# Attention tail reworked: row normalisation moved from VectorE to ScalarE and GpSimd, a four-deep output ring, and small tiles packed into shared SBUF

A Trainium2 kernel in raw Bass, reviewed for correctness before it was run.

## The reference

~~~python
import numpy as np
import jax
import jax.numpy as jnp
def _softmax(x, axis=-1):
    return jax.nn.softmax(x, axis=axis)
def _gelu(x):
    return jax.nn.gelu(x, approximate=True)
def _silu(x):
    return jax.nn.silu(x)
def _sigmoid(x):
    return jax.nn.sigmoid(x)
def _layernorm(x, axis=-1, eps=1e-05):
    m = jnp.mean(x, axis=axis, keepdims=True)
    v = jnp.var(x, axis=axis, keepdims=True)
    return (x - m) / jnp.sqrt(v + eps)
def _scatter_add(tgt, idx, src, axis=0):
    return tgt.at[idx].add(src)
def _segment_sum(src, seg, n):
    return jax.ops.segment_sum(src, seg, n)
kernel_name = 'mk_prb_d1_jaxref_r4_e87aea'
def setup_inputs(seed: int=0):
    np.random.seed(seed)
    _w = jnp.asarray
    def _L0_attn_setup():
        import jax, jax.numpy as jnp
        import numpy as np
        B, S, D = (2, 512, 256)
        H = 16
        DK = 256
        DV = 256
        EPS = 1e-05
        key = jax.random.key(seed)
        k1, k2, k3, k4 = jax.random.split(key, 4)
        x = jax.random.normal(k1, (B, S, D), dtype=jnp.float32)
        Wq = jax.random.normal(k2, (DK, D), dtype=jnp.float32) * 0.02
        Wk = jax.random.normal(k3, (DK, D), dtype=jnp.float32) * 0.02
        Wv = jax.random.normal(k4, (DV, D), dtype=jnp.float32) * 0.02
        return {'x': x, 'Wq': Wq, 'Wk': Wk, 'Wv': Wv}
    _L0_attn_in = _L0_attn_setup()
    def _L0_ffn_setup():
        import jax, jax.numpy as jnp
        import numpy as np
        D_MODEL = 256
        HIDDEN = 1024
        NUM_EXPERTS = 8
        TOP_K = 2
        key = jax.random.key(seed)
        k_x, k_g, k_in, k_out = jax.random.split(key, 4)
        bound_in = 1.0 / HIDDEN
        bound_out = 1.0 / D_MODEL
        x = jax.random.normal(k_x, (2, 512, D_MODEL), dtype=jnp.float32)
        w_gate = jax.random.uniform(k_g, (NUM_EXPERTS, D_MODEL), dtype=jnp.float32, minval=-D_MODEL ** (-0.5), maxval=D_MODEL ** (-0.5))
        w_in = jax.random.uniform(k_in, (NUM_EXPERTS, HIDDEN, D_MODEL), dtype=jnp.float32, minval=-bound_in, maxval=bound_in)
        w_out = jax.random.uniform(k_out, (NUM_EXPERTS, D_MODEL, HIDDEN), dtype=jnp.float32, minval=-bound_out, maxval=bound_out)
        return {'x': x, 'w_gate': w_gate, 'w_in': w_in, 'w_out': w_out}
    _L0_ffn_in = _L0_ffn_setup()
    _d = {'L0_attn_x': _L0_attn_in['x'], 'L0_attn_Wq': _L0_attn_in['Wq'], 'L0_attn_Wk': _L0_attn_in['Wk'], 'L0_attn_Wv': _L0_attn_in['Wv'], 'L0_ffn_w_gate': _L0_ffn_in['w_gate'], 'L0_ffn_w_in': _L0_ffn_in['w_in'], 'L0_ffn_w_out': _L0_ffn_in['w_out']}
    _x0 = _d['L0_attn_x']
    _d['L0_attn_x'] = jax.random.normal(jax.random.fold_in(jax.random.key(seed), 1), (4, 1024, 256), dtype=_x0.dtype)
    del _x0
    return _d
def reference(L0_attn_x, L0_attn_Wq, L0_attn_Wk, L0_attn_Wv, L0_ffn_w_gate, L0_ffn_w_in, L0_ffn_w_out):
    def _L0_attn_ref(x, Wq, Wk, Wv):
        import jax, jax.numpy as jnp
        import numpy as np
        B, S, D = (2, 512, 256)
        H = 16
        DK = 256
        DV = 256
        EPS = 1e-05
        b, s, d = x.shape
        dkh = DK // H
        dvh = DV // H
        Q = (x @ Wq.T).reshape(H, b, s, dkh)
        K = (x @ Wk.T).reshape(H, b, s, dkh)
        V = (x @ Wv.T).reshape(H, b, s, dvh)
        scores = jnp.einsum('hbqd,hbkd->hbqk', Q, K)
        atten = jax.nn.softmax(scores, axis=-1)
        out = jnp.einsum('hbqk,hbkd->hbqd', atten, V).reshape(b, s, -1)
        y = out + x
        mu = jnp.mean(y, axis=(1, 2), keepdims=True)
        var = jnp.var(y, axis=(1, 2), keepdims=True)
        return (y - mu) / jnp.sqrt(var + EPS)
    def _L0_ffn_ref(x, w_gate, w_in, w_out):
        import jax, jax.numpy as jnp
        import numpy as np
        D_MODEL = 256
        HIDDEN = 1024
        NUM_EXPERTS = 8
        TOP_K = 2
        B, S, D = x.shape
        E = w_in.shape[0]
        xt = x.reshape(-1, D)
        logits = (xt @ w_gate.T).astype(jnp.float32)
        top_logits, top_idx = jax.lax.top_k(logits, TOP_K)
        top_gates = jax.nn.softmax(top_logits, axis=-1).astype(x.dtype)
        gates = (jax.nn.one_hot(top_idx, E, dtype=x.dtype) * top_gates[..., None]).sum(axis=1)
        y = jnp.zeros_like(xt)
        for e in range(E):
            h = xt @ w_in[e].T
            y = y + gates[:, e:e + 1] * (h @ w_out[e].T)
        return y.reshape(B, S, D)
    x = L0_attn_x
    xn = _layernorm(x, axis=-1)
    x = x + _L0_attn_ref(xn, L0_attn_Wq, L0_attn_Wk, L0_attn_Wv) + _L0_ffn_ref(xn, L0_ffn_w_gate, L0_ffn_w_in, L0_ffn_w_out)
    return x
_drawn_inputs = setup_inputs
def setup_inputs(seed=0):
    import zlib
    import numpy as np
    out = dict(_drawn_inputs(seed))
    spreads = {}
    factors = {'L0_attn_Wq': 8.0,
     'L0_attn_Wk': 8.0,
     'L0_attn_Wv': 8.0,
     'L0_ffn_w_gate': 22.411,
     'L0_ffn_w_in': 8.0,
     'L0_ffn_w_out': 8.0}
    for name, (base, spread) in spreads.items():
        noise = np.random.default_rng([zlib.crc32(name.encode()), seed]).standard_normal(out[name].shape)
        drawn = base * np.exp(spread * noise) if base else spread * noise
        out[name] = jnp.asarray(drawn.astype(out[name].dtype))
    for name, factor in factors.items():
        out[name] = (out[name] * factor).astype(out[name].dtype)
    return out
~~~

## The kernel before

This version passed the check below.

Parts that the change does not touch are left out, as marked.

~~~python
import concourse.bass as bass
from concourse import mybir
from contextlib import ExitStack
FP32 = mybir.dt.float32
FP32R = mybir.dt.float32r
BF16 = mybir.dt.bfloat16
ALU = mybir.AluOpType
ACT = mybir.ActivationFunctionType
AX = mybir.AxisListType
P = 128
EPS = 1e-5
BIG = 3e38
def attention_and_experts(nc, x, wq_t, wk_t, wv_t, wg_t, w_in, w_out_t, out):
    BATCH, S, D = x.shape
    T = BATCH * S
    NT = T // P
    KT = D // P
    HEADS = 16
    DH = D // HEADS
    NB = HEADS * BATCH
    TB = T // NB
    G = D // DH
    POS = TB * G
    NKT = POS // P
    HALF = POS // 2
    TC = 4
    CH = TC * P
    NC = T // CH
    BC = CH // TB
    E, HID, _ = w_in.shape
    HU = HID // 2 // P
    VW = DH + 1
    TERMS = 3
    FR = DH * TERMS
    SR = FR + 2
    ROWS = P // 2
    SLOTS = 4
    TPB = NT // BATCH
    EARLY = BATCH - 1
    LAG = 2
    AHEAD = 8
    PAIR = 2
    SETS = 3
    BY_VECTOR = E // 4
    x_v = x.rearrange("a (t p) d -> p (a t) d", p=P)
    out_v = out.rearrange("a (t p) d -> p (a t) d", p=P)
    qk_d = nc.dram_tensor("qk_d", [G, 2, 2, DH, T], FP32, kind="Internal").ap()
    feat_d = nc.dram_tensor("feat_d", [NB, 2, 2, DH, POS], FP32, kind="Internal").ap()
    v_d = nc.dram_tensor("v_d", [T, 2, NKT * VW], FP32, kind="Internal").ap()
    ctx = ExitStack()
    with ctx:
        def sb(name, shape, dt=FP32):
            return ctx.enter_context(nc.sbuf_tensor(name, shape, dt))
        def sem(name, n=None):
            if n is None:
                return ctx.enter_context(nc.semaphore(name))
            return [ctx.enter_context(nc.semaphore(f"{name}{i}")) for i in range(n)]
# ... lines 58 to 60 left out
        mtl = sb("mtl", [P, KT, E, D], FP32R)
        wqkh = sb("wqkh", [P, 2, KT, D], FP32R)
        wqkl = sb("wqkl", [P, 2, KT, D], FP32R)
        wvgh = sb("wvgh", [P, KT, D + E], FP32R)
        wvgl = sb("wvgl", [P, KT, D + E], FP32R)
        ident = sb("ident", [P, P])
        onesm = sb("onesm", [P, P])
        xth = sb("xth", [P, SETS, KT, CH], FP32R)
        xtl = sb("xtl", [P, SETS, KT, CH], FP32R)
        stage = sb("stage", [P, 2, 2 * KT, CH])
        wqk = stage[:, 1, 0:2].rearrange("p k t -> p (k t)").rearrange("p (f k d) -> p f k d", f=2, k=KT)
        wvg = stage[:, 1, 2:4].rearrange("p k t -> p (k t)")[:, 0:KT * (D + E)].rearrange("p (k o) -> p k o", k=KT)
        vstage = sb("vstage", [P, TC, 2, NKT, VW])
# ... lines 74 to 76 left out
        var = sb("var", [P, TC])
        veps = sb("veps", [P, TC])
        rstd = sb("rstd", [P, TC])
        mhalf = sb("mhalf", [P, 8])
        epst = sb("epst", [P, 8])
        zero = sb("zero", [P, 8])
        lg = sb("lg", [P, NT, E])
        rank = sb("rank", [P, E])
        picks = sb("picks", [P, 4, NT, E])
        eq, oh1, oh2, lm = (picks[:, i] for i in range(4))
        gates = sb("gates", [P, NT, E])
        top1 = sb("top1", [P, NT])
        top2 = sb("top2", [P, NT])
        first = sb("first", [P, NT])
        gap = sb("gap", [P, NT])
        ex = sb("ex", [P, NT])
        gs = sb("gs", [P, NT])
        g1 = sb("g1", [P, NT])
        g2 = sb("g2", [P, NT])
        wp = sb("wp", [P, 4, POS])
        scaled_by = wp[:, 0:2, :].rearrange("p s (e d) -> p s e d", d=D)
        vsum = wp[:, 2, 0:2 * D].rearrange("p (s d) -> p s d", s=2)
        late_scaled = stage[:, 0].rearrange("p k t -> p (k t)").rearrange("p (s e d) -> p s e d", s=2, d=D)
        late_vsum = stage[:, 1, 0].rearrange("p (s d) -> p s d", s=2)
        outs = [stage[:, i // 2, 2 * (i % 2):2 * (i % 2) + 2].rearrange("p k (t d) -> p (k t) d", d=D) for i in range(4)]
# ... lines 102 to 107 left out
        WS = len(win)
        vb = sb("vb", [P, 2, NKT, VW])
        weights = [picks[:].rearrange("p i t e -> p (i t e)"), vstage[:].rearrange("p t o k v -> p (t o k v)")[:, 0:POS]]
        weights += [wp[:, i, :] for i in (3, 0, 1, 2)]
        negm = sb("negm", [P, 2, NKT])
        mpart = sb("mpart", [P, 2, 2, NKT], FP32R)
        ot = sb("ot", [P, 6, 2, TB])
        rden = sb("rden", [P, 4, 4])
        att = sb("att", [P, D])
        ystat = sb("ystat", [P, NT, 6])
        bmv = sb("bmv", [P, BATCH, 2])
        dev2 = sb("dev2", [P, BATCH])
        bmean = sb("bmean", [P, BATCH, 2])
        bvar = sb("bvar", [P, BATCH])
        brstd = sb("brstd", [P, BATCH])
        bshift = sb("bshift", [P, BATCH])
        ps = ctx.enter_context(nc.psum_tensor("ps", [P, 8, 512], FP32))
        XT_BANK = (0, 1)
        PROJECT_BANK = (2, 3)
        M_BANK = ((4, 5), (6, 7))
        MAX_BANK = (0, 2)
        ST_BANK = (4, 5, 7)
        Y_BANK = (4, 5, 7, 6)
        PV_BANK = 6
        MEAN_BANK = (1, 3)
# ... lines 133 to 175 left out
        turn_ready = sem("turn_ready")
        turn_done = sem("turn_done")
        msplit = sem("msplit")
        mt_ready = sem("mt_ready")
        mrow_in = sem("mrow_in", SLOTS)
        rden_done = sem("rden_done")
        y_done = sem("y_done")
        ystat_done = sem("ystat_done")
        fin_d = sem("fin_d")
        fin_pe = sem("fin_pe")
        fin_pool = sem("fin_pool")
        zd_done = sem("zd_done")
        z_done = sem("z_done")
        o_done = sem("o_done")
        o_out = sem("o_out", 4)
# ... lines 191 to 201 left out
                    max_turn[n + 2, qt] = next_turn()
                if n == 0 and qt == 2:
                    first_turn[1] = next_turn()
                if qt == 2 * LAG - 1 and n % 2 == 1 and n > 1:
                    row_turn[(n - 3) // 2] = next_turn()
        row_turn[NB // 2 - 1] = next_turn()
        def sums_of(t):
            late = t >= NT - 2 * TC
            return (late_scaled if late else scaled_by)[:, t % 2], (late_vsum if late else vsum)[:, t % 2]
        def y_bank_of(t, j):
            return Y_BANK[j] if t < NT - 1 else PV_BANK
        def feature_loads(n):
            for half in range(2):
# ... lines 215 to 220 left out
                yield kf, slice(first + 2 * DH, first + FR), slice(0, HALF), feat_d[n, 1, 0, :, keys]
        def value_loads(n, par):
            for o in range(2):
                yield (vb[o * TB:(o + 1) * TB, par].rearrange("p k v -> p (k v)"),
# ... lines 225 to 229 left out
        def _(sp):
            def load_x(c):
                sp.dma_start(acc[:, TC * c:TC * (c + 1), :], x_v[:, TC * c:TC * (c + 1), :]).then_inc(x_in[c], 16)
            def load_weights(e, s):
                i = 2 * e + s
                slot, earlier = i % WS, i - WS
                if earlier >= 0:
                    sp.wait_ge(*((m_ready, KT * (earlier // 2 + 1)) if earlier % 2 else (half_done, earlier // 2 + 1)))
                rows = slice(e * HID + s * HU * P, e * HID + (s + 1) * HU * P)
                for half, w in ((win, w_in), (wout, w_out_t)):
                    sp.dma_start(half[slot], w.rearrange("e h d -> (e h) d")[rows, :]
                                 .rearrange("(p h) d -> p h d", h=HU)).then_inc(w_in_s[slot], 16)
            def qk_out(c):
                for o in range(2 * KT):
                    for half, done in enumerate((qk_hi, qk_lo)):
                        sp.wait_ge(done, 4 * c + o + 1)
                        sp.dma_start(qk_d[o % 2 * G // 2:(o % 2 + 1) * G // 2, o // 2, half, :, c * CH:(c + 1) * CH],
                                     stage[:, half, o, :]).then_inc(qk_stored, 16)
            def regroup(n):
                c = n // BC
                if n % BC == 0:
                    sp.wait_ge(qk_stored, 128 * (c + 1))
                sp.dma_start(feat_d[n].rearrange("f h d (g t) -> (f h d) g t", t=TB),
                             qk_d[:, :, :, :, n * TB:(n + 1) * TB].rearrange("g f h d t -> (f h d) g t")
# ... lines 254 to 256 left out
            for dst, w in ((wvg[:, :, 0:D], wv_t), (wvg[:, :, D:D + E], wg_t), (wqk[:, 0], wq_t), (wqk[:, 1], wk_t)):
                sp.dma_start(dst, w.rearrange("(k p) o -> p k o", p=P)).then_inc(w_small, 16)
            load_weights(0, 1)
            for e in range(1, E):
# ... lines 261 to 264 left out
                if e == E // 2:
                    qk_out(0)
            sp.wait_ge(m_ready, KT * (E - 2))
            for c in range(NC // 2, NC):
                load_x(c)
            qk_out(1)
            def features(n):
                slot = n % SLOTS
                for dst, rows, columns, source in feature_loads(n):
                    sp.dma_start(dst[rows, slot, columns].bitcast(FP32), source).then_inc(feat_in[slot], 16)
            def values(n):
                par = n % 2
                for dst, source in value_loads(n, par):
                    sp.dma_start(dst, source).then_inc(vb_in[par], 16)
            def max_rows(n):
                slot, par = n % SLOTS, n % 2
                if n < 2:
                    sp.wait_ge(turn_done, first_turn[n] + 1)
                else:
                    sp.wait_ge(pv_evac, n - 1)
                for half in range(2):
                    first = half * ROWS + FR
                    sp.dma_start(qf[first:first + 2, slot, :].bitcast(FP32), ot[0:2 * NKT, 4:6, par, :]
                                 ).then_inc(mrow_in[slot], 16)
            for n in range(AHEAD):
                regroup(n)
            sp.wait_ge(att_const, 2)
            sp.wait_ge(m_ready, KT * E)
            for n in range(SLOTS):
                sp.wait_ge(regrouped[n % AHEAD], 16 * (n // AHEAD + 1))
                features(n)
            for c in range(PAIR, NC):
                qk_out(c)
            sp.wait_ge(v_stored, 16 * NC)
            values(0)
            max_rows(0)
            for n in range(NB - 1):
                max_rows(n + 1)
                if n:
                    sp.wait_ge(pv_done, NKT * n)
                values(n + 1)
                if n + AHEAD < NB:
                    regroup(n + AHEAD)
                if n + SLOTS < NB:
                    for half in range(2):
                        sp.wait_ge(st_ready[half], NKT * (n + 1))
                    sp.wait_ge(regrouped[(n + SLOTS) % AHEAD], 16 * ((n + SLOTS) // AHEAD + 1))
                    features(n + SLOTS)
            pieces = [(c, c % 4, 0, TC) for c in range(EARLY * NC // BATCH)]
            pieces += [(c, c % 4, h * TC // 2, TC // 2) for c in range(EARLY * NC // BATCH, NC) for h in range(2)]
            for i, (c, p, t, n) in enumerate(pieces):
                sp.wait_ge(o_done, i + 1)
                sp.dma_start(out_v[:, TC * c + t:TC * c + t + n, :], outs[p][:, t:t + n]).then_inc(o_out[p], 16)
            for p in range(4):
                sp.wait_ge(o_out[p], 16 * sum(slot == p for _, slot, _, _ in pieces))
        @block.gpsimd
        def _(pool):
            nc.gpsimd.memset(ident[:], 0.0).then_inc(const_step, 1)
            nc.gpsimd.memset(onesm[:], 1.0 / P).then_inc(const_step, 1)
            for value, tile in ((-0.5, mhalf), (EPS, epst), (0.0, zero)):
                nc.gpsimd.memset(tile[:], value).then_inc(const_step, 1)
            for e in range(E):
                nc.gpsimd.memset(rank[:, e:e + 1], float(E - e)).then_inc(const_step, 1)
            pool.wait_ge(const_step, 5 + E)
            nc.gpsimd.affine_select(out=ident[:], in_=ident[:], compare_op=ALU.not_equal, fill=1.0,
                                    base=0, pattern=[[-1, P]], channel_multiplier=1).then_inc(const_step, 1)
            nc.gpsimd.memset(kf[:].bitcast(FP32), 1.0).then_inc(att_const, 1)
            def scale_of_chunk(c):
                pool.wait_ge(mv_done, 2 * (c + 1))
                nc.gpsimd.tensor_tensor(veps[:], var[:], epst[:, 0:TC], ALU.add).then_inc(veps_done, 1)
                pool.wait_ge(veps_done, c + 1)
                nc.gpsimd.tensor_tensor(rstd[:], veps[:], mhalf[:, 0:TC], ALU.pow).then_inc(rstd_done, 1)
            for c in range(NC // 2):
                scale_of_chunk(c)
            def add_scaled(t):
                tile = acc[:, bass.ds(t, 1), :].rearrange("p o d -> p (o d)")
                scaled, total = sums_of(t)
                for j in range(E // 2 - BY_VECTOR):
                    pool.wait_ge(ff_scaled[j], 2 * (t + 1))
                nc.gpsimd.tensor_tensor(scaled[:, 0:2], scaled[:, 0:2], scaled[:, 2:4], ALU.add).then_inc(ff_step, 1)
                pool.wait_ge(ff_step, 3 * t + 1)
                nc.gpsimd.tensor_tensor(scaled[:, 0], scaled[:, 0], scaled[:, 1], ALU.add).then_inc(ff_step, 1)
                for j in range(BY_VECTOR):
                    pool.wait_ge(ff_added[j], 2 * (t + 1))
                pool.wait_ge(ff_step, 3 * t + 2)
                nc.gpsimd.tensor_tensor(total, total, scaled[:, 0], ALU.add).then_inc(ff_step, 1)
                pool.wait_ge(ff_step, 3 * t + 3)
                nc.gpsimd.tensor_tensor(tile, tile, total, ALU.add).then_inc(ff_sum, 1)
            def residual(pair):
                pool.wait_ge(turn_done, row_turn[pair] + 1)
                nc.gpsimd.tensor_tensor(xn[:, bass.ds(pair, 1), :].rearrange("p o d -> p (o d)"),
                                        xn[:, bass.ds(pair, 1), :].rearrange("p o d -> p (o d)"),
                                        att[:], ALU.add).then_inc(y_done, 1)
            def max_halves(n):
                par = n % 2
                pool.wait_ge(turn_done, max_turn[n, NKT - 1] + 1)
                if n in (2, 3):
                    pool.wait_ge(turn_ready, first_turn[n - 2] + 1)
                elif n > 3:
                    pool.wait_ge(mt_ready, n - 3)
                nc.gpsimd.tensor_tensor(mpart[:, par, 0], negm[:, par], zero[:], ALU.add).then_inc(msplit, 1)
                pool.wait_ge(msplit, 2 * n + 1)
                nc.gpsimd.tensor_tensor(mpart[:, par, 1], negm[:, par], mpart[:, par, 0].bitcast(FP32), ALU.subtract
                                        ).then_inc(msplit, 1)
            for t in range(NT):
                if t % TC == 0 and t // TC + NC // 2 < NC:
                    scale_of_chunk(t // TC + NC // 2)
                add_scaled(t)
                if t == NT - TC - 1:
                    max_halves(0)
                elif t == NT - 2:
                    max_halves(1)
            for n in range(2, NB):
                if n % 2 == 1 and n >= 5:
                    residual((n - 5) // 2)
                max_halves(n)
            def batch_rstd(part, entries):
                pool.wait_ge(fin_d, 7 * part + 6)
                nc.gpsimd.tensor_tensor(brstd[:, entries], bvar[:, entries],
                                        mhalf[:, 0:entries.stop - entries.start], ALU.pow).then_inc(fin_pool, 1)
            batch_rstd(0, slice(0, EARLY))
            residual(NB // 2 - 2)
# ... lines 387 to 389 left out
        def _(act):
            act.wait_ge(w_small, 64)
            nc.scalar.copy(wvgh[:], wvg).then_inc(w_hi, 1)
            nc.scalar.copy(wqkh[:], wqk).then_inc(w_hi, 1)
            def m_out(e):
                for dh in range(KT):
                    act.wait_ge(m_ready, KT * e + dh + 1)
                    nc.scalar.copy(mth[:, dh, bass.ds(e, 1), :].rearrange("p o d -> p (o d)"),
                                   ps[:, M_BANK[e % 2][dh], 0:D]).then_inc(mh_done, 1)
            def xt_out(c):
                if c >= SETS:
                    act.wait_ge(y_ready[-1], TC * (c - SETS + 1))
                for kt in range(KT):
                    act.wait_ge(xt_psum, KT * c + kt + 1)
                    nc.scalar.copy(xth[:, c % SETS, kt, :], ps[:, XT_BANK[kt], :]).then_inc(xth_done, 1)
            def v_out(c, t):
                if t == 0:
                    act.wait_ge(ones_done, 1)
                    act.wait_ge(v_stored, 16 * c)
                act.wait_ge(project_ready, 2 * TC * c + t + 1)
                bank = PROJECT_BANK[t % 2]
                nc.scalar.copy(lg[:, TC * c + t, :], ps[:, bank, D:D + E]).then_inc(v_evac, 1)
                nc.scalar.copy(vstage[:, t, :, :, 0:DH], ps[:, bank, 0:D]
                               .rearrange("p (k o d) -> p o k d", o=2, d=DH)).then_inc(v_evac, 1)
# ... lines 414 to 476 left out
            def exps(n, j, h, b):
                unit = NKT * n + 2 * j + h
                if unit == 2 and b == 0:
                    act.wait_ge(ff_sum, NT - 1)
                act.wait_ge(st_ready[b], unit + 1)
                used = NKT * n + 2 * j + b - len(weights)
                if h == 0 and used >= 0:
                    act.wait_ge(pv_done, used + 1)
                nc.scalar.activation(weight_tile(n, j, b)[:, h * HALF:(h + 1) * HALF], ps[:, ST_BANK[(2 * unit + b) % 3], :],
                                     ACT.Exp).then_inc(exp_done, 1)
            def pv_out(n):
                act.wait_ge(pv_done, NKT * (n + 1))
                groups = 4
                if n + 2 < NB:
                    act.wait_ge(mt_ready, n + 1)
                    act.wait_ge(mrow_in[n % SLOTS], 32 * (n // SLOTS + 1))
                    groups = 6
                if n >= 2:
                    act.wait_ge(turn_ready, row_turn[n // 2 - 1] + 1)
                nc.scalar.copy(ot[:, 0:groups, n % 2, :], ps[:, PV_BANK, 0:groups * TB].rearrange("p (g t) -> p g t", t=TB)
                               ).then_inc(pv_evac, 1)
            for n in range(NB):
                for j in range(NKT // 2):
                    for h, b in ((0, 0), (0, 1), (1, 0), (1, 1)):
                        exps(n, j, h, b)
                        if n == 0 and b == 1 and BY_VECTOR <= 2 * j + h < E // 2:
                            scale_experts(NT - 1, 2 * j + h)
                        if (j, h, b) == (LAG - 1, 1, 0) and n:
                            pv_out(n - 1)
            pv_out(NB - 1)
            act.wait_ge(fin_d, 14)
            for p in range(2):
                act.wait_ge(o_done, EARLY * NC // BATCH)
                first_tile = EARLY * TPB + TC * p
                for h in range(2):
                    t = slice(h * TC // 2, (h + 1) * TC // 2)
                    nc.scalar.activation(xn[:, first_tile + t.start:first_tile + t.stop, :], xn[:, first_tile + t.start:first_tile + t.stop, :], ACT.Identity,
                                         bias=bshift[:, EARLY:BATCH], scale=brstd[:, EARLY:BATCH]).then_inc(z_done, 1)
        @block.vector
        def _(dve):
            nc.vector.memset(vstage[:, :, :, :, DH:VW], 1.0).then_inc(ones_done, 1)
            nc.vector.memset(ot[:], 0.0).then_inc(att_const, 1)
            def token_statistics(c):
                dve.wait_ge(x_in[c], 16)
# ... lines 521 to 523 left out
                dve.wait_ge(stats_done, TC * (c + 1))
                nc.vector.tensor_tensor(part[:, 0], st[:, :, 1], st[:, :, 4], ALU.add).then_inc(part_done, 1)
                nc.vector.tensor_tensor(part[:, 1], st[:, :, 1], st[:, :, 4], ALU.subtract).then_inc(part_done, 1)
                nc.vector.tensor_tensor(part[:, 2], st[:, :, 2], st[:, :, 5], ALU.add).then_inc(part_done, 1)
                dve.wait_ge(part_done, 4 * c + 3)
                nc.vector.tensor_scalar(mean[:], part[:, 0], 0.5, None, ALU.mult).then_inc(mv_done, 1)
                nc.vector.scalar_tensor_tensor(out=part[:, 3], in0=part[:, 1], scalar=0.25, in1=part[:, 1],
                                               op0=ALU.mult, op1=ALU.mult).then_inc(part_done, 1)
                dve.wait_ge(part_done, 4 * c + 4)
                nc.vector.scalar_tensor_tensor(out=var[:], in0=part[:, 2], scalar=1.0 / D, in1=part[:, 3],
                                               op0=ALU.mult, op1=ALU.add).then_inc(mv_done, 1)
            def normalise_tokens(c):
                dve.wait_ge(rstd_done, c + 1)
# ... lines 537 to 597 left out
            def add_experts(t, j):
                tile = acc[:, bass.ds(t, 1), :].rearrange("p o d -> p (o d)")
                if j == 0 and t >= 2:
                    dve.wait_ge(ff_sum, t - 1)
                if j == 0 and t == NT - 2 * TC:
                    dve.wait_ge(qk_stored, 128 * NC)
                dve.wait_ge(y_ready[j], t + 1)
                for h, total in enumerate((tile, sums_of(t)[1])):
# ... lines 606 to 609 left out
                    if j == 0 and h == 1:
                        nc.vector.tensor_scalar(total, product, gate, None, ALU.mult).then_inc(ff_added[j], 1)
                    else:
                        nc.vector.scalar_tensor_tensor(out=total, in0=product, scalar=gate, in1=total,
                                                       op0=ALU.mult, op1=ALU.add).then_inc(ff_added[j], 1)
            def maxima(n, qt):
                turn = max_turn[n, qt]
                if qt == 0 and n >= 2:
                    dve.wait_ge(msplit, 2 * (n - 1))
                dve.wait_ge(turn_ready, turn + 1)
                b = MAX_BANK[turn % 2]
                nc.vector.tensor_reduce(negm[:, n % 2, qt:qt + 1], ps[:, b:b + 2, :].rearrange("p b c -> p (b c)"),
                                        AX.X, ALU.max, negate=True).then_inc(turn_done, 1)
            def first_rows(n):
                turn = first_turn[n]
                dve.wait_ge(turn_ready, turn + 1)
                nc.vector.tensor_copy(ot[0:2 * NKT, 4:6, n, :], ps[0:2 * NKT, MAX_BANK[turn % 2], 0:P].rearrange("p (g t) -> p g t", t=TB)
                                      ).then_inc(turn_done, 1)
            def normalise(pair):
                turn = row_turn[pair]
                o = ps[:, MAX_BANK[turn % 2], :].rearrange("p (g c v) -> p g c v", g=4, c=4)
                dve.wait_ge(turn_ready, turn + 1)
                nc.vector.reciprocal(rden[:], o[:, :, :, DH]).then_inc(rden_done, 1)
                dve.wait_ge(rden_done, pair + 1)
                if pair:
                    dve.wait_ge(y_done, pair)
                nc.vector.tensor_tensor(att[:].rearrange("p (c g d) -> p g c d", c=4, g=4), o[:, :, :, 0:DH],
                                        rden[:].unsqueeze(3).to_broadcast([P, 4, 4, DH]), ALU.mult
                                        ).then_inc(turn_done, 1)
            def statistics(pair):
                dve.wait_ge(y_done, pair + 1)
                nc.vector.bn_stats(ystat[:, pair, :], xn[:, pair, :]).then_inc(ystat_done, 1)
            token_statistics(0)
            normalise_tokens(0)
# ... lines 644 to 662 left out
            for o in range(2, 4):
                qk_lo_half(1, o)
            dve.wait_ge(const_step, 6 + E)
            first_choice(0)
            second_choice(0)
# ... lines 668 to 700 left out
            for n in range(NB - 2):
                for qt in range(NKT):
# ... lines 703 to 705 left out
                    if n == 0 and qt == E // 2 - 1:
                        dve.wait_ge(ff_scaled[-1], 2 * NT)
                        nc.vector.memset(ps[:, PV_BANK, 0:POS // 4 + P], 0.0).then_inc(att_const, 1)
                    if n == 0 and qt == 2:
                        first_rows(1)
                    if n % 2 == 1 and n > 1:
                        if qt == 2 * LAG - 1:
                            normalise((n - 3) // 2)
                        elif qt == NKT - 1:
                            statistics((n - 3) // 2)
            def aggregate(part, entries):
                dve.wait_ge(ystat_done, TPB * entries.stop)
                for b in range(entries.start, entries.stop):
                    last_aggr = nc.vector.bn_aggr(bmv[:, b, :], ystat[:, b * TPB:(b + 1) * TPB, :].rearrange("p t s -> p (t s)"))
                last_aggr.then_inc(fin_d, 1)
            def deviations(part, entries):
                n = entries.stop - entries.start
                dve.wait_ge(fin_pe, 2 * part + 1)
# ... lines 724 to 728 left out
                dve.wait_ge(fin_d, 7 * part + 3)
                nc.vector.tensor_tensor(dev2[:, entries], dev2[:, entries], dev2[:, entries], ALU.mult).then_inc(fin_d, 1)
            def variances(part, entries):
                dve.wait_ge(fin_pe, 2 * part + 2)
                nc.vector.tensor_tensor(bvar[:, entries], bmean[:, entries, 1],
                                        ps[:, MEAN_BANK[1], 0:entries.stop - entries.start], ALU.add).then_inc(fin_d, 1)
                dve.wait_ge(fin_d, 7 * part + 5)
                nc.vector.tensor_scalar(bvar[:, entries], bvar[:, entries], EPS, None, ALU.add).then_inc(fin_d, 1)
                dve.wait_ge(fin_pool, part + 1)
                nc.vector.scalar_tensor_tensor(out=bshift[:, entries], in0=bmean[:, entries, 0], scalar=-1.0,
                                               in1=brstd[:, entries], op0=ALU.mult, op1=ALU.mult).then_inc(fin_d, 1)
            early, late = slice(0, EARLY), slice(EARLY, BATCH)
            aggregate(0, early)
            deviations(0, early)
            variances(0, early)
            dve.wait_ge(ff_sum, NT)
            dve.wait_ge(fin_d, 7)
            for c in range(EARLY * NC // BATCH):
                if c == BATCH - 1:
                    normalise(NB // 2 - 2)
                elif c == BATCH:
                    statistics(NB // 2 - 2)
                b = c * BATCH // NC
                nc.vector.tensor_scalar(xn[:, TC * c:TC * (c + 1), :], xn[:, TC * c:TC * (c + 1), :], brstd[:, b:b + 1], bshift[:, b:b + 1],
                                        ALU.mult, ALU.add).then_inc(zd_done, 1)
                dve.wait_ge(zd_done, c + 1)
                if c >= 4:
                    dve.wait_ge(o_out[c % 4], 16)
                nc.vector.tensor_tensor(outs[c % 4], xn[:, TC * c:TC * (c + 1), :], acc[:, TC * c:TC * (c + 1), :], ALU.add).then_inc(o_done, 1)
            normalise(NB // 2 - 1)
            statistics(NB // 2 - 1)
# ... lines 760 to 762 left out
            for p in range(2):
                c = EARLY * NC // BATCH + p
                dve.wait_ge(o_out[c % 4], 16 * (c // 4))
                for h in range(2):
# ... lines 767 to 769 left out
                    nc.vector.tensor_tensor(outs[c % 4][:, t], xn[:, first_tile + t.start:first_tile + t.stop, :], acc[:, first_tile + t.start:first_tile + t.stop, :],
                                            ALU.add).then_inc(o_done, 1)
        @block.tensor
        def _(pe):
# ... lines 774 to 846 left out
            def y_bank(t, j):
# ... lines 848 to 853 left out
                elif t == NT - 1:
                    pe.wait_ge(ff_scaled[-1 if j == 0 else j - 1 - BY_VECTOR], 2 * (NT - 1) if j == 0 else 2 * NT)
                tokens = slice(t % TC * P, (t % TC + 1) * P)
                products = [(v, m, kt) for kt in range(KT) for v, m in ((xth, mth), (xth, mtl), (xtl, mth))]
# ... lines 858 to 872 left out
                            project_qk(c, 2 * (i - 2) + j // 2)
                    y_bank(t, j)
            def half_rows(half, last):
                return slice(half * ROWS, half * ROWS + last)
            def free_turn(turn):
                if turn >= 2:
                    pe.wait_ge(turn_done, turn - 1)
            def max_scores(n, qt, halves=(0, 1)):
                u, turn = n % SLOTS, max_turn[n, qt]
                if qt == 0:
                    pe.wait_ge(feat_in[u], 128 * (n // SLOTS + 1))
                free_turn(turn)
                for half in halves:
# ... lines 886 to 888 left out
                if halves != (1,):
                    last.then_inc(turn_ready, 1)
            def scores(n, j, h, half):
                u, unit = n % SLOTS, NKT * n + 2 * j + h
                if j == 0 and h == 0:
                    pe.wait_ge(mrow_in[u], 32 * (n // SLOTS + 1))
                if unit:
                    pe.wait_ge(exp_done, 2 * unit - 2 + half)
                if 2 * unit + half < len(ST_BANK):
                    y_of_bank = Y_BANK.index(ST_BANK[2 * unit + half])
                    pe.wait_ge(*((ff_added[y_of_bank], 2 * (NT - 1)) if y_of_bank < BY_VECTOR else (ff_scaled[y_of_bank - BY_VECTOR], 2 * (NT - 1))))
                rows = half_rows(half, SR)
                nc.tensor.matmul(ps[:, ST_BANK[(2 * unit + half) % 3], :], kf[rows, u, j * P:(j + 1) * P],
                                 qf[rows, u, h * HALF:(h + 1) * HALF], start=True, stop=True
                                 ).then_inc(st_ready[half], 1)
            def crossed_scores(n, j, h):
# ... lines 905 to 908 left out
                scores(n, j, h, 1)
            def sum_values(n, j, b):
                if j == 0 and b == 0:
                    pe.wait_ge(vb_in[n % 2], 32 * (n // 2 + 1))
# ... lines 913 to 923 left out
            def to_token_rows(pair):
                turn = row_turn[pair]
                pe.wait_ge(pv_evac, 2 * pair + 2)
                free_turn(turn)
                for g in range(4):
                    last = nc.tensor.transpose(ps[:, MAX_BANK[turn % 2], g * P:(g + 1) * P],
                                               ot[:, g].rearrange("p b t -> p (b t)"), ident[:])
                last.then_inc(turn_ready, 1)
            def maxima_to_rows(n):
                pe.wait_ge(msplit, 2 * (n + 1))
                source = mpart[:, n % 2].bitcast(FP32).rearrange("p w q -> p (w q)")
                if n < 2:
                    turn = first_turn[n]
                    free_turn(turn)
                    nc.tensor.transpose(ps[0:2 * NKT, MAX_BANK[turn % 2], 0:P], source, ident[:]).then_inc(turn_ready, 1)
                else:
                    nc.tensor.transpose(ps[0:2 * NKT, PV_BANK, 4 * TB:4 * TB + P], source, ident[:]).then_inc(mt_ready, 1)
            def mean_over_partitions(part, entries, which):
                n = entries.stop - entries.start
                if which == 0:
                    pe.wait_ge(fin_d, 7 * part + 1)
                    nc.tensor.matmul(ps[:, MEAN_BANK[0], 0:2 * n], onesm[:], bmv[:, entries, :].rearrange("p b s -> p (b s)"),
                                     start=True, stop=True).then_inc(fin_pe, 1)
                else:
                    pe.wait_ge(fin_d, 7 * part + 4)
                    nc.tensor.matmul(ps[:, MEAN_BANK[1], 0:n], onesm[:], dev2[:, entries], start=True, stop=True
                                     ).then_inc(fin_pe, 1)
            pe.wait_ge(qk_lo, 4 * NC)
            pe.wait_ge(att_const, 2)
            for t in range(NT - 2 * TC, NT - 1):
                for j in range(E // 2):
                    y_bank(t, j)
# ... lines 956 to 961 left out
            for n in range(NB):
                for j in range(NKT // 2):
                    for h in range(2):
                        crossed_scores(n, j, h)
                        if n == 0 and j < E // 4:
                            y_bank(NT - 1, 2 * j + h)
                        if n == 0 and j == 1 and h == 0:
                            maxima_to_rows(1)
                        if n == NB - 2 and j in (1, 3) and h == 0:
                            mean_over_partitions(0, slice(0, EARLY), j // 2)
                        if j >= LAG:
                            sum_values(n, j - LAG, h)
                        elif n:
                            sum_values(n - 1, NKT // 2 + j - LAG, h)
                        if n and j == LAG - 1 and h == 1:
                            if n + 1 < NB:
                                maxima_to_rows(n + 1)
                            if n % 2 == 1 and n > 1:
                                to_token_rows((n - 3) // 2)
            for j in range(NKT // 2 - LAG, NKT // 2):
# ... lines 982 to 986 left out
def build(nc, arrays, out_shape):
    args = [nc.dram_tensor(name, a.shape, mybir.dt.from_np(a.dtype), kind="ExternalInput").ap()
            for name, a in arrays.items()]
    result = nc.dram_tensor("result", out_shape, FP32, kind="ExternalOutput").ap()
# ... lines 991 to 1012 left out
~~~

## The change

The change takes the per-pair division away from VectorE, which is busy with the score maxima. ScalarE copies the transposed rows out of PSUM, and GpSimd computes the reciprocal, the product and the residual. The evacuated value sums in `ot` get a ring of `HELD = 4` slots, so ScalarE waits less for the transposes. Both halves of each value sum are issued together. To pay for the space, gate scratch, `rows`, `att` and `ystat` share `choice`, and `onesm` lives in `gates` once the experts are finished.

~~~diff
--- before.py
+++ after.py
@@ -39,8 +39,9 @@
     EARLY = BATCH - 1
     LAG = 2
     AHEAD = 8
     PAIR = 2
+    HELD = 4
     SETS = 3
     BY_VECTOR = E // 4
     x_v = x.rearrange("a (t p) d -> p (a t) d", p=P)
     out_v = out.rearrange("a (t p) d -> p (a t) d", p=P)
@@ -63,9 +64,8 @@
         wqkl = sb("wqkl", [P, 2, KT, D], FP32R)
         wvgh = sb("wvgh", [P, KT, D + E], FP32R)
         wvgl = sb("wvgl", [P, KT, D + E], FP32R)
         ident = sb("ident", [P, P])
-        onesm = sb("onesm", [P, P])
         xth = sb("xth", [P, SETS, KT, CH], FP32R)
         xtl = sb("xtl", [P, SETS, KT, CH], FP32R)
         stage = sb("stage", [P, 2, 2 * KT, CH])
         wqk = stage[:, 1, 0:2].rearrange("p k t -> p (k t)").rearrange("p (f k d) -> p f k d", f=2, k=KT)
@@ -79,21 +79,16 @@
         rstd = sb("rstd", [P, TC])
         mhalf = sb("mhalf", [P, 8])
         epst = sb("epst", [P, 8])
         zero = sb("zero", [P, 8])
-        lg = sb("lg", [P, NT, E])
+        choice = sb("choice", [P, 2 * NT * E])
+        lg = choice[:, 0:NT * E].rearrange("p (t e) -> p t e", e=E)
         rank = sb("rank", [P, E])
         picks = sb("picks", [P, 4, NT, E])
         eq, oh1, oh2, lm = (picks[:, i] for i in range(4))
         gates = sb("gates", [P, NT, E])
-        top1 = sb("top1", [P, NT])
-        top2 = sb("top2", [P, NT])
-        first = sb("first", [P, NT])
-        gap = sb("gap", [P, NT])
-        ex = sb("ex", [P, NT])
-        gs = sb("gs", [P, NT])
-        g1 = sb("g1", [P, NT])
-        g2 = sb("g2", [P, NT])
+        onesm = gates[:].rearrange("p t e -> p (t e)")[:, 0:P]
+        top1, top2, first, gap, ex, gs, g1, g2 = (choice[:, NT * (E + i):NT * (E + i + 1)] for i in range(8))
         wp = sb("wp", [P, 4, POS])
         scaled_by = wp[:, 0:2, :].rearrange("p s (e d) -> p s e d", d=D)
         vsum = wp[:, 2, 0:2 * D].rearrange("p (s d) -> p s d", s=2)
         late_scaled = stage[:, 0].rearrange("p k t -> p (k t)").rearrange("p (s e d) -> p s e d", s=2, d=D)
@@ -110,12 +105,14 @@
         weights = [picks[:].rearrange("p i t e -> p (i t e)"), vstage[:].rearrange("p t o k v -> p (t o k v)")[:, 0:POS]]
         weights += [wp[:, i, :] for i in (3, 0, 1, 2)]
         negm = sb("negm", [P, 2, NKT])
         mpart = sb("mpart", [P, 2, 2, NKT], FP32R)
-        ot = sb("ot", [P, 6, 2, TB])
+        ot = sb("ot", [P, 6, HELD, TB])
         rden = sb("rden", [P, 4, 4])
-        att = sb("att", [P, D])
-        ystat = sb("ystat", [P, NT, 6])
+        rows = choice[:, 0:16 * VW].rearrange("p (g c v) -> p g c v", g=4, c=4)
+        minus = sb("minus", [P, 4, 4])
+        att = choice[:, 0:D]
+        ystat = choice[:, 16 * VW:16 * VW + 6 * NT].rearrange("p (t s) -> p t s", s=6)
         bmv = sb("bmv", [P, BATCH, 2])
         dev2 = sb("dev2", [P, BATCH])
         bmean = sb("bmean", [P, BATCH, 2])
         bvar = sb("bvar", [P, BATCH])
@@ -178,10 +175,13 @@
         msplit = sem("msplit")
         mt_ready = sem("mt_ready")
         mrow_in = sem("mrow_in", SLOTS)
         rden_done = sem("rden_done")
+        rows_copied = sem("rows_copied")
+        rows_step = sem("rows_step")
         y_done = sem("y_done")
         ystat_done = sem("ystat_done")
+        means_const = sem("means_const")
         fin_d = sem("fin_d")
         fin_pe = sem("fin_pe")
         fin_pool = sem("fin_pool")
         zd_done = sem("zd_done")
@@ -204,8 +204,11 @@
                     first_turn[1] = next_turn()
                 if qt == 2 * LAG - 1 and n % 2 == 1 and n > 1:
                     row_turn[(n - 3) // 2] = next_turn()
         row_turn[NB // 2 - 1] = next_turn()
+        copied_turns = [row_turn[pair] for pair in range(NB // 2 - 1)]
+        def served(turn):
+            return turn + 1 - sum(row <= turn for row in copied_turns)
         def sums_of(t):
             late = t >= NT - 2 * TC
             return (late_scaled if late else scaled_by)[:, t % 2], (late_vsum if late else vsum)[:, t % 2]
         def y_bank_of(t, j):
@@ -276,16 +279,16 @@
                 par = n % 2
                 for dst, source in value_loads(n, par):
                     sp.dma_start(dst, source).then_inc(vb_in[par], 16)
             def max_rows(n):
-                slot, par = n % SLOTS, n % 2
+                slot = n % SLOTS
                 if n < 2:
-                    sp.wait_ge(turn_done, first_turn[n] + 1)
+                    sp.wait_ge(turn_done, served(first_turn[n]))
                 else:
                     sp.wait_ge(pv_evac, n - 1)
                 for half in range(2):
                     first = half * ROWS + FR
-                    sp.dma_start(qf[first:first + 2, slot, :].bitcast(FP32), ot[0:2 * NKT, 4:6, par, :]
+                    sp.dma_start(qf[first:first + 2, slot, :].bitcast(FP32), ot[0:2 * NKT, 4:6, n % HELD, :]
                                  ).then_inc(mrow_in[slot], 16)
             for n in range(AHEAD):
                 regroup(n)
             sp.wait_ge(att_const, 2)
@@ -319,10 +322,9 @@
                 sp.wait_ge(o_out[p], 16 * sum(slot == p for _, slot, _, _ in pieces))
         @block.gpsimd
         def _(pool):
             nc.gpsimd.memset(ident[:], 0.0).then_inc(const_step, 1)
-            nc.gpsimd.memset(onesm[:], 1.0 / P).then_inc(const_step, 1)
-            for value, tile in ((-0.5, mhalf), (EPS, epst), (0.0, zero)):
+            for value, tile in ((-0.5, mhalf), (EPS, epst), (0.0, zero), (-1.0, minus)):
                 nc.gpsimd.memset(tile[:], value).then_inc(const_step, 1)
             for e in range(E):
                 nc.gpsimd.memset(rank[:, e:e + 1], float(E - e)).then_inc(const_step, 1)
             pool.wait_ge(const_step, 5 + E)
@@ -350,15 +352,24 @@
                 nc.gpsimd.tensor_tensor(total, total, scaled[:, 0], ALU.add).then_inc(ff_step, 1)
                 pool.wait_ge(ff_step, 3 * t + 3)
                 nc.gpsimd.tensor_tensor(tile, tile, total, ALU.add).then_inc(ff_sum, 1)
             def residual(pair):
-                pool.wait_ge(turn_done, row_turn[pair] + 1)
-                nc.gpsimd.tensor_tensor(xn[:, bass.ds(pair, 1), :].rearrange("p o d -> p (o d)"),
-                                        xn[:, bass.ds(pair, 1), :].rearrange("p o d -> p (o d)"),
-                                        att[:], ALU.add).then_inc(y_done, 1)
+                tile = xn[:, bass.ds(pair, 1), :].rearrange("p o d -> p (o d)")
+                if pair == NB // 2 - 1:
+                    pool.wait_ge(turn_done, served(row_turn[pair]))
+                    nc.gpsimd.tensor_tensor(tile, tile, att, ALU.add).then_inc(y_done, 1)
+                    return
+                pool.wait_ge(rows_copied, pair + 1)
+                nc.gpsimd.tensor_tensor(rden[:], rows[:, :, :, DH], minus[:], ALU.pow).then_inc(rows_step, 1)
+                pool.wait_ge(rows_step, 2 * pair + 1)
+                nc.gpsimd.tensor_tensor(rows[:, :, :, 0:DH], rows[:, :, :, 0:DH],
+                                        rden[:].unsqueeze(3).to_broadcast([P, 4, 4, DH]), ALU.mult).then_inc(rows_step, 1)
+                pool.wait_ge(rows_step, 2 * pair + 2)
+                tile = xn[:, bass.ds(pair, 1), :].rearrange("p o (c g d) -> p (o g) c d", c=4, g=4)
+                nc.gpsimd.tensor_tensor(tile, tile, rows[:, :, :, 0:DH], ALU.add).then_inc(y_done, 1)
             def max_halves(n):
                 par = n % 2
-                pool.wait_ge(turn_done, max_turn[n, NKT - 1] + 1)
+                pool.wait_ge(turn_done, served(max_turn[n, NKT - 1]))
                 if n in (2, 3):
                     pool.wait_ge(turn_ready, first_turn[n - 2] + 1)
                 elif n > 3:
                     pool.wait_ge(mt_ready, n - 3)
@@ -373,8 +384,10 @@
                 if t == NT - TC - 1:
                     max_halves(0)
                 elif t == NT - 2:
                     max_halves(1)
+            pool.wait_ge(ff_sum, NT)
+            nc.gpsimd.memset(onesm, 1.0 / P).then_inc(means_const, 1)
             for n in range(2, NB):
                 if n % 2 == 1 and n >= 5:
                     residual((n - 5) // 2)
                 max_halves(n)
@@ -490,20 +503,29 @@
                 if n + 2 < NB:
                     act.wait_ge(mt_ready, n + 1)
                     act.wait_ge(mrow_in[n % SLOTS], 32 * (n // SLOTS + 1))
                     groups = 6
-                if n >= 2:
-                    act.wait_ge(turn_ready, row_turn[n // 2 - 1] + 1)
-                nc.scalar.copy(ot[:, 0:groups, n % 2, :], ps[:, PV_BANK, 0:groups * TB].rearrange("p (g t) -> p g t", t=TB)
+                if n >= HELD:
+                    act.wait_ge(turn_ready, row_turn[(n - HELD) // 2] + 1)
+                nc.scalar.copy(ot[:, 0:groups, n % HELD, :], ps[:, PV_BANK, 0:groups * TB].rearrange("p (g t) -> p g t", t=TB)
                                ).then_inc(pv_evac, 1)
+            def copy_rows(pair):
+                turn = row_turn[pair]
+                act.wait_ge(turn_ready, turn + 1)
+                if pair:
+                    act.wait_ge(y_done, pair)
+                nc.scalar.copy(rows, ps[:, MAX_BANK[turn % 2], :].rearrange("p (g c v) -> p g c v", g=4, c=4)[:, :, :, 0:VW]
+                               ).then_inc(rows_copied, 1)
             for n in range(NB):
                 for j in range(NKT // 2):
                     for h, b in ((0, 0), (0, 1), (1, 0), (1, 1)):
                         exps(n, j, h, b)
                         if n == 0 and b == 1 and BY_VECTOR <= 2 * j + h < E // 2:
                             scale_experts(NT - 1, 2 * j + h)
                         if (j, h, b) == (LAG - 1, 1, 0) and n:
                             pv_out(n - 1)
+                    if j == LAG - 1 and n % 2 == 1 and n > 1:
+                        copy_rows((n - 3) // 2)
             pv_out(NB - 1)
             act.wait_ge(fin_d, 14)
             for p in range(2):
                 act.wait_ge(o_done, EARLY * NC // BATCH)
@@ -628,13 +650,12 @@
             def normalise(pair):
                 turn = row_turn[pair]
                 o = ps[:, MAX_BANK[turn % 2], :].rearrange("p (g c v) -> p g c v", g=4, c=4)
                 dve.wait_ge(turn_ready, turn + 1)
+                dve.wait_ge(y_done, pair)
                 nc.vector.reciprocal(rden[:], o[:, :, :, DH]).then_inc(rden_done, 1)
-                dve.wait_ge(rden_done, pair + 1)
-                if pair:
-                    dve.wait_ge(y_done, pair)
-                nc.vector.tensor_tensor(att[:].rearrange("p (c g d) -> p g c d", c=4, g=4), o[:, :, :, 0:DH],
+                dve.wait_ge(rden_done, 1)
+                nc.vector.tensor_tensor(att.rearrange("p (c g d) -> p g c d", c=4, g=4), o[:, :, :, 0:DH],
                                         rden[:].unsqueeze(3).to_broadcast([P, 4, 4, DH]), ALU.mult
                                         ).then_inc(turn_done, 1)
             def statistics(pair):
                 dve.wait_ge(y_done, pair + 1)
@@ -708,11 +729,9 @@
                         nc.vector.memset(ps[:, PV_BANK, 0:POS // 4 + P], 0.0).then_inc(att_const, 1)
                     if n == 0 and qt == 2:
                         first_rows(1)
                     if n % 2 == 1 and n > 1:
-                        if qt == 2 * LAG - 1:
-                            normalise((n - 3) // 2)
-                        elif qt == NKT - 1:
+                        if qt == NKT - 1:
                             statistics((n - 3) // 2)
             def aggregate(part, entries):
                 dve.wait_ge(ystat_done, TPB * entries.stop)
                 for b in range(entries.start, entries.stop):
@@ -743,11 +762,9 @@
             variances(0, early)
             dve.wait_ge(ff_sum, NT)
             dve.wait_ge(fin_d, 7)
             for c in range(EARLY * NC // BATCH):
-                if c == BATCH - 1:
-                    normalise(NB // 2 - 2)
-                elif c == BATCH:
+                if c == BATCH:
                     statistics(NB // 2 - 2)
                 b = c * BATCH // NC
                 nc.vector.tensor_scalar(xn[:, TC * c:TC * (c + 1), :], xn[:, TC * c:TC * (c + 1), :], brstd[:, b:b + 1], bshift[:, b:b + 1],
                                         ALU.mult, ALU.add).then_inc(zd_done, 1)
@@ -875,9 +892,12 @@
             def half_rows(half, last):
                 return slice(half * ROWS, half * ROWS + last)
             def free_turn(turn):
                 if turn >= 2:
-                    pe.wait_ge(turn_done, turn - 1)
+                    if turn - 2 in copied_turns:
+                        pe.wait_ge(rows_copied, copied_turns.index(turn - 2) + 1)
+                    else:
+                        pe.wait_ge(turn_done, served(turn - 2))
             def max_scores(n, qt, halves=(0, 1)):
                 u, turn = n % SLOTS, max_turn[n, qt]
                 if qt == 0:
                     pe.wait_ge(feat_in[u], 128 * (n // SLOTS + 1))
@@ -926,9 +946,9 @@
                 pe.wait_ge(pv_evac, 2 * pair + 2)
                 free_turn(turn)
                 for g in range(4):
                     last = nc.tensor.transpose(ps[:, MAX_BANK[turn % 2], g * P:(g + 1) * P],
-                                               ot[:, g].rearrange("p b t -> p (b t)"), ident[:])
+                                               ot[:, g, 2 * pair % HELD:2 * pair % HELD + 2].rearrange("p b t -> p (b t)"), ident[:])
                 last.then_inc(turn_ready, 1)
             def maxima_to_rows(n):
                 pe.wait_ge(msplit, 2 * (n + 1))
                 source = mpart[:, n % 2].bitcast(FP32).rearrange("p w q -> p (w q)")
@@ -940,14 +960,15 @@
                     nc.tensor.transpose(ps[0:2 * NKT, PV_BANK, 4 * TB:4 * TB + P], source, ident[:]).then_inc(mt_ready, 1)
             def mean_over_partitions(part, entries, which):
                 n = entries.stop - entries.start
                 if which == 0:
+                    pe.wait_ge(means_const, 1)
                     pe.wait_ge(fin_d, 7 * part + 1)
-                    nc.tensor.matmul(ps[:, MEAN_BANK[0], 0:2 * n], onesm[:], bmv[:, entries, :].rearrange("p b s -> p (b s)"),
+                    nc.tensor.matmul(ps[:, MEAN_BANK[0], 0:2 * n], onesm, bmv[:, entries, :].rearrange("p b s -> p (b s)"),
                                      start=True, stop=True).then_inc(fin_pe, 1)
                 else:
                     pe.wait_ge(fin_d, 7 * part + 4)
-                    nc.tensor.matmul(ps[:, MEAN_BANK[1], 0:n], onesm[:], dev2[:, entries], start=True, stop=True
+                    nc.tensor.matmul(ps[:, MEAN_BANK[1], 0:n], onesm, dev2[:, entries], start=True, stop=True
                                      ).then_inc(fin_pe, 1)
             pe.wait_ge(qk_lo, 4 * NC)
             pe.wait_ge(att_const, 2)
             for t in range(NT - 2 * TC, NT - 1):
@@ -968,12 +989,13 @@
                         if n == 0 and j == 1 and h == 0:
                             maxima_to_rows(1)
                         if n == NB - 2 and j in (1, 3) and h == 0:
                             mean_over_partitions(0, slice(0, EARLY), j // 2)
-                        if j >= LAG:
-                            sum_values(n, j - LAG, h)
-                        elif n:
-                            sum_values(n - 1, NKT // 2 + j - LAG, h)
+                        for b in range(2 * h):
+                            if j >= LAG:
+                                sum_values(n, j - LAG, b)
+                            elif n:
+                                sum_values(n - 1, NKT // 2 + j - LAG, b)
                         if n and j == LAG - 1 and h == 1:
                             if n + 1 < NB:
                                 maxima_to_rows(n + 1)
                             if n % 2 == 1 and n > 1:
~~~

## The check

The check is the build for the chip, then a run in the instruction-level simulator with its race detector on. The run must end, and the outputs must be finite and agree with the reference within bounds. The ways it can end:

A. it passes
B. a data race: two accesses to the same memory (SBUF, PSUM or DRAM) that nothing orders, a PSUM bank conflict among them
C. a semaphore race: a wait that different increments can meet, or an increment or clear that is not ordered with a wait and can change what the wait sees
D. deadlock or hang: instructions wait on each other for ever, whether the build finds the cycle, the simulator stops, or the run times out
E. NaN or inf turns up in an output or on the way
F. wrong values: finite, but they differ from the reference by more than the check allows
G. a read of memory that was never written or still holds another tile's data, or an access out of bounds
H. the build refuses the kernel: no space, an operand or instruction that the hardware rules do not allow, or a check of the builder such as low-precision accumulation
I. the chip stops the program with an error

## The review, before the run

Sizes: NT=32, NB=64, NKT=8, TB=64, VW=17, SLOTS=4, HELD=4.

**Ring `ot`, groups 0 to 3.** `pv_out(n)` writes slot n%4. `to_token_rows(pair)` reads slots `2 * pair % HELD` and the next one after `pv_evac >= 2*pair+2`. Reuse waits on `row_turn[(n - HELD) // 2]`, the transpose that read the same slot. Safe.

**Ring `ot`, groups 4 and 5.** These carry the negated row maxima.
- `maxima_to_rows(m)` for m >= 2 puts block m's maxima in `PV_BANK` from column `4 * TB`. The m-th block raises `mt_ready` to m-1.
- `pv_out(n)` waits for `mt_ready >= n+1`, so the maxima it copies belong to block n+2. It stores them in `ot[:, 4:6, n % HELD]`.
- The reader is `max_rows(n)`. It waits for `pv_evac >= n-1`, that is for `pv_out(n-2)`, whose slot is (n-2)%4. It then reads `ot[0:2 * NKT, 4:6, n % HELD, :]`.

With two slots, n-2 and n had the same index. With four they never do:
- `max_rows(0)` and `max_rows(1)` read what `first_rows` wrote in slots 0 and 1. Correct.
- `max_rows(2)` needs slot 0 but reads slot 2. `max_rows(3)` needs slot 1 but reads slot 3. Both slots still hold the zeros of `memset(ot[:], 0.0)`.
- `max_rows(4)` reads slot 0, which holds block 2's maxima. Every later block likewise gets the maxima of block n-2.

This is ordered, so the race detector has nothing to report. `att_const` covers the memset, `pv_evac` covers `pv_out(n-4)`, and the `mrow_in[n % SLOTS]` wait holds `pv_out(n)` back until the read lands. The bytes were written, so it is not an uninitialised read either.

**Numerical effect.** A softmax tolerates any row shift that keeps exp in range. Here q and k have a standard deviation of about 0.16·16 = 2.56 per component. A query's norm is about 10, so its largest of 1024 scores is about 10·2.56·3.2 ≈ 84, with a spread above 10. fp32 exp overflows at about 88.7. Blocks 2 and 3 subtract zero, so hundreds of their 1024 rows reach inf. The denominator becomes inf, inf times its reciprocal gives NaN, and the batch statistics spread the NaN.

**Turn accounting.** `served(turn)` drops copied turns from `turn_done`. `free_turn` waits on `rows_copied` when turn-2 was copied. `copied_turns` covers pairs 0 to 30, matching `copy_rows` at n = 3, 5, …, 63. Pair 31 stays on VectorE. Counts agree.

**`rows`, `rden`, `att`.** `copy_rows(pair)` waits for `y_done >= pair`. GpSimd orders its three steps with `rows_step` 2·pair+1 and 2·pair+2. The last `normalise` waits for `y_done >= 31` before it touches `rden` and `att`. Safe.

**`choice`.** `lg` takes columns 0–255 and the eight vectors 256–511. `rows` takes 0–271 and `ystat` 272–463. The gate scratch feeds `gates`, whose last use precedes block 3. No live overlap.

**`onesm` in `gates`.** GpSimd's memset follows `ff_sum >= NT`, behind all `ff_scaled` and `ff_added` waits. TensorE waits for `means_const`. Safe.

**`const_step`.** Dropping `onesm` and adding `minus` keeps 5+E.

**`sum_values`.** `range(2 * h)` issues b = 0 and 1 at h=1, with the same total. ScalarE's tile reuse at step j needs the sum of tile j-3, issued in step j-1. No cycle.

**Residual layout.** The `(o g) c d` view of `xn` matches `rows` in g, c, d order. It merges a size-one axis, so a strict builder could object. That is a small risk.

Least trusted place: the slot index in `max_rows`.

A 3%, B 3%, C 1%, D 2%, E 81%, F 7%, G 1%, H 2%, I 0%.

Forecast: E

## The result

The version produced NaN or inf.

~~~text
NonfiniteError: dt.float32@ps_set+3584:[[4096, 128], [1, 512]]_acted has 67 nonfinite elements, 0.10223388671875%
~~~

## The repair

A later version passed the same check. Against the failing version:

~~~diff
--- before.py
+++ after.py
@@ -281,19 +281,19 @@
                     sp.dma_start(dst, source).then_inc(vb_in[par], 16)
             def max_rows(n):
                 slot = n % SLOTS
                 if n < 2:
                     sp.wait_ge(turn_done, served(first_turn[n]))
                 else:
                     sp.wait_ge(pv_evac, n - 1)
                 for half in range(2):
                     first = half * ROWS + FR
-                    sp.dma_start(qf[first:first + 2, slot, :].bitcast(FP32), ot[0:2 * NKT, 4:6, n % HELD, :]
+                    sp.dma_start(qf[first:first + 2, slot, :].bitcast(FP32), ot[0:2 * NKT, 4:6, n if n < 2 else (n - 2) % HELD, :]
                                  ).then_inc(mrow_in[slot], 16)
             for n in range(AHEAD):
                 regroup(n)
             sp.wait_ge(att_const, 2)
             sp.wait_ge(m_ready, KT * E)
             for n in range(SLOTS):
                 sp.wait_ge(regrouped[n % AHEAD], 16 * (n // AHEAD + 1))
                 features(n)
             for c in range(PAIR, NC):
~~~

## Why

The fault is one index. In `max_rows` the change turned the source of the copy from `ot[0:2 * NKT, 4:6, par, :]` into `ot[0:2 * NKT, 4:6, n % HELD, :]`. That names the slot of block n, but from block 2 on the data for block n was put in the slot of block n-2.

**Who fills the slot.** `maxima_to_rows(m)` for m >= 2 transposes block m's negated maxima into `PV_BANK` from column `4 * TB`. `pv_out(n)` waits with `act.wait_ge(mt_ready, n + 1)`, so what it copies into groups 4 and 5 belongs to block n+2. It stores them in `ot[:, 0:groups, n % HELD, :]`. Block n's maxima are therefore in slot (n-2) % HELD, and `sp.wait_ge(pv_evac, n - 1)` correctly waits for `pv_out(n-2)`. With the former two slots, n-2 and n had the same parity and the old index was right. With `HELD = 4` they are always two slots apart.

**What was read.** `max_rows(2)` reads slot 2. Its only earlier writer is `nc.vector.memset(ot[:], 0.0)`. `pv_out(2)` cannot have written it, because `act.wait_ge(mrow_in[n % SLOTS], 32 * (n // SLOTS + 1))` holds it until the two copies of `max_rows(2)` land. So the shift rows of `qf` for block 2 are zero and its scores reach `exp` unshifted. Block 3 reads slot 3 and fares the same. From block 4 on, each block gets the maxima of block n-2.

**The message.** Offset 3584 is 7·512, which is bank 7, one of `ST_BANK`. The suffix `_acted` fits the output of the `exp` in `exps`. The first `exp` of block 2 has unit 8·2 = 16 and b = 0, so 2·unit + b = 32, and 32 % 3 = 2 selects `ST_BANK[2]`, bank 7.

The count agrees too. 67 of 128·512 = 65536 elements is 0.1022%. Components of q and k have a deviation near 2.56, so an unshifted score has a deviation near 2.56²·4 ≈ 26, and fp32 `exp` overflows near 88.7, about 3.4 deviations out. A normal tail gives about 0.04% there, and sums of products have heavier tails. With the right shift no score would be above about zero.

**The repair.** The only line changed is the source index, now `n if n < 2 else (n - 2) % HELD`. Blocks 0 and 1 keep the slots that `first_rows` fills, and every later block reads the slot that `pv_out(n-2)` wrote. This cures the cause: no bound, wait or input was changed.

The new read is still ordered against reuse of its slot. The next writer is `pv_out(n+2)`, and ScalarE has by then passed the `mrow_in` wait of `pv_out(n)`, which covers the copies of `max_rows(n)`.

The rest of the change is the same in the passing version: `served`, `copy_rows`, `choice`, `onesm` in `gates` and the new order of `sum_values`. None of it caused the failure.

**Not settled.** Other units of blocks 2 and 3 also use bank 7, and the message names no trip. That the first `exp` of block 2 was the one reported is an inference. How far later blocks would go wrong is not run.

## On a chip

Yes: the wrong slot is read in an order that the waits fix, so a chip would feed zeros to blocks 2 and 3 and another block's maxima to every block from 4 on. This rests on the code; whether ScalarE's `exp` would give inf or some saturated value for such scores, no skill page states, but saturated weights would in general be wrong too.

## The review in hindsight

The review found the fault and chose the right letter. The step that decided it was to ask which block's maxima `pv_out(n)` carries, "copies belong to block n+2", and then to put the reader's slot beside the writer's: "With two slots, n-2 and n had the same index. With four they never do".

It also ruled out B and G by naming the wait that orders each access and the memset that wrote the bytes. The estimate of 84, with a spread above 10, against 88.7 pointed to E: a wrong shift that keeps `exp` in range cancels in the softmax, and these scores leave that range.

The run ended before the review's chain did. The review followed the inf through the denominator to NaN and the batch statistics, whereas the simulator stopped on nonfinite elements tied to a score bank, which is a step earlier.

## What to carry to other kernels

When a ring grows deeper, recompute every slot index from the trip that wrote the data, not from the trip that reads it. An index such as n % 2 can hide a lag of two trips that becomes visible at any greater depth. Semaphore counts and a race detector need not show this, because the wait can name the right producer while the address names another slot. Where a buffer is zeroed first, a wrong slot can give finite, initialised bytes, so follow what those bytes do in the arithmetic.
